# A change to a kernel

A Trainium2 kernel in raw Bass. Each change is traced through the code before it is run; then its result is given, and at the end why.

## The kernel

This version passes the check below. Parts that the changes do not touch are left out, as marked.

~~~python
from contextlib import ExitStack
import numpy as np
import concourse.bass as bass
from concourse import mybir
ALU = mybir.AluOpType
ACT = mybir.ActivationFunctionType
F32 = mybir.dt.float32
U32 = mybir.dt.uint32
I32 = mybir.dt.int32
AX = mybir.AxisListType.X
P = 128
NT = 32
TB = 2
NB = 4
NBLK = NT // TB
CUT = 12
NPAIR = (27, 11)
# ... lines 18 to 22 left out
CONSTS = {"ident": 128, "tri": 64, "gt": 128, "cos": 64, "sin": 64, "mg": 8, "eid": 1,
          "lt": 128, "one": 128, "jj": 2 * 27}
PARAMS = {
# ... lines 26 to 46 left out
TURNS = {
    "s1": {"dve": (10.17, 23.15, 49.37, 52.41, 54.23, 55.19, 62.92, 68, 74.46, 75.48, 83.78, 84.04),
           "pool": (-0.05, 6.78, 41.83, 43.57, 51.27, 51.27),
           "pe": (30.33, 42.57, 45.42, 45.75, 53.59, 62.13, 62.2, 63.79, 64.37, 64.44, 64.93, 74.12, 83.62, 83.75),
           "act": (39.1, 61.79, 64.76, 67.6, 67.6, 67.6, 67.63, 67.82, 69.24, 70.26)},
# ... lines 52 to 92 stand in the diff
           "pe": (17.1, 30.31, 30.98, 31.78, 52.82)},
    "s5": {"sp": (-56,),
           "pool": (-34.17, -29.5, 19.9, 19.9),
# ... lines 96 to 112 stand in the diff
    def __init__(self, sems, names):
        self.sems, self.names = sems, names.split()
        self.count = [0] * len(sems)
    def at(self, n, name):
        return self.sems[n % len(self.sems)], n // len(self.sems) * len(self.names) + self.names.index(name) + 1
    def sig(self, n, name):
        sem, value = self.at(n, name)
        self.count[n % len(self.sems)] += 1
        assert self.count[n % len(self.sems)] == value, (n, name)
        return sem, 1
class Loads:
    def __init__(self, sem, each=1):
        self.sem, self.each = sem, each
    def sig(self):
        return self.sem, 16
    def at(self, n=0):
        return self.sem, 16 * self.each * (n + 1)
class Banks:
# ... lines 131 to 135 left out
        self.place, self.before = {}, {}
    def take(self, ring, key, steps, n, name):
        banks = self.rings[ring]
        b = banks[self.turn[ring] % len(banks)]
        self.turn[ring] += 1
        self.place[key], self.before[key] = (b, self.uses[b]), self.freed[b]
        self.uses[b] += 1
        self.freed[b] = (steps, n, name)
        return self.tensors[b]
    def used(self, key):
        return self.before[key] is not None
    def empty(self, key):
        steps, n, name = self.before[key]
        return steps.at(n, name)
    def made(self, key):
        return self.full_s[self.place[key][0]], 1
    def full(self, key):
        b, k = self.place[key]
        return self.full_s[b], k + 1
    def of(self, key):
        return self.tensors[self.place[key][0]]
def weave(parts):
    at = [[start + turns[0], i] for i, (start, turns, _) in enumerate(parts)]
# ... lines 159 to 168 left out
def build(nc, t, out):
    ctx = ExitStack()
    with ctx:
        def sb(name, n, parts=P, dt=F32):
            return ctx.enter_context(nc.sbuf_tensor(name, [parts, n], dt))
        def sem(name):
            return ctx.enter_context(nc.semaphore(name))
        def steps(name, lanes, names):
            return Steps([sem(f"{name}_{i}") for i in range(lanes)], names)
        SB = {n: sb("c_" + n, w) for n, w in {**CONSTS, **PARAMS}.items()}
        EARLY = sb("EARLY", 2568 + 1024 + 2048 + 2048)
        X = sb("X", NT * 256)[:, :].rearrange("p (t c) -> p t c", t=NT)
        BIG = sb("BIG", 12448)
        acst = sb("acst", 64)
        mhalf = sb("mhalf", 8)
# ... lines 184 to 197 stand in the diff
        small = [sb(f"small{i}", 400) for i in range(4)]
        bank = Banks([ctx.enter_context(nc.psum_tensor(f"ps{i}", [P, 512], F32)) for i in range(8)],
                     [sem(f"full{i}") for i in range(8)],
                     RINGS)
        ident = SB["ident"][:, :]
# ... lines 203 to 206 left out
        convw = SB["convw"][:, :].rearrange("p (f k) -> p f k", f=4)
        kvro = SB["w_kvro"][:, :].rearrange("p (m k n) -> p m k n", m=4, k=2)
        mix = SB["mix"][:, :].rearrange("p (m k) -> p m k", m=3)
# ... lines 210 to 216 stand in the diff
        moe_r = BIG[:, 12320:12334].rearrange("p (k n) -> p k n", k=2)
# ... lines 218 to 224 stand in the diff
            def __init__(self, arena, base=0, store=None):
                self.arena, self.base, self.store, self.top = arena, base, store, 0
            def cut(self, n, parts=P):
                self.base += n
                return self.arena[0:parts, self.base - n:self.base]
# ... lines 230 to 236 left out
        l_x = [Loads(sem(f"l_x{n}")) for n in range(8)]
        l_ident, l_win = Loads(sem("l_ident")), Loads(sem("l_win"), 2)
        l_s1 = Loads(sem("l_s1"), 7)
# ... lines 240 to 252 stand in the diff
        for i in range(2):
            L = Lane(AR[i], 0, small[i])
# ... lines 255 to 271 left out
        def pe_s1(e, n):
# ... lines 273 to 319 left out
            for i in range(TB):
                for b in range(2):
                    ts = slice(i * P + 64 * b, i * P + 64 * b + 64)
# ... lines 323 to 332 left out
            e.matmul(ps[:, :], SB["gt"][:, :], L.Gh.rearrange("p t f n -> p (t f n)"), start=True, stop=True,
                     skip_group_check=True).then_inc(*bank.made(k("L")))
# ... lines 335 to 341 left out
            for f in range(4):
                for i in range(TB):
                    for b in range(2):
                        rows, c0 = slice(64 * b, 64 * b + 64), i * 256 + f * 64
                        m = e.matmul(ys[b][:, c0:c0 + 64], L.xt[rows, i, f, :], L.Gh[rows, i, f, :], start=True, stop=True,
                                     skip_group_check=True)
                        if f == 3 and i == 1:
                            m.then_inc(*bank.made(k(f"y{b}")))
            for i in range(TB):
# ... lines 351 to 357 left out
                for f in range(4):
                    m = e.matmul(ps[:, 0:256], L.xt[:, i, f, :], w_out[:, f, :], start=f == 0, stop=f == 3,
                                 skip_group_check=True)
# ... lines 361 to 371 left out
        def dve_s1(e, n):
            L, k, t0 = s1[n % 2], lambda g: ("s1", n, g), n * TB
# ... lines 374 to 398 left out
            for g in range(2):
                e.wait_ge(*bank.full(k(f"c{g}")))
                for f in (2 * g, 2 * g + 1):
                    src = bank.of(k(f"c{g}"))[:, f % 2 * 256:f % 2 * 256 + 256]
# ... lines 403 to 484 left out
        def pool_s1(e, n):
            L, k, t0 = s1[n % 2], lambda g: ("s1", n, g), n * TB
# ... lines 487 to 519 left out
        pr = []
# ... lines 521 to 601 left out
        for i, base in enumerate((AR[2], BIG)):
# ... lines 603 to 606 left out
            pm, pt = L.cut(1024), L.cut(1024)
# ... lines 608 to 630 left out
        def pe_s2(e, n):
# ... lines 632 to 708 left out
            def project(i):
# ... lines 710 to 713 left out
                for q in range(8):
                    m = e.matmul(ps[:, 0:256], L.qT[:, q, i * P:i * P + P], Bw[:, q, :], start=q == 0, stop=q == 7,
                                 skip_group_check=True)
# ... lines 717 to 739 left out
        def dve_s2(e, n):
            L, k, t0 = s2[n % 2], lambda g: ("s2", n, g), n * TB
# ... lines 742 to 752 left out
            def shift(i, a):
                src = bank.of(k(f"sc{i}{a}"))[:, :].rearrange("p (h l) -> p h l", h=8)
# ... lines 755 to 854 left out
        def pool_s2(e, n):
# ... lines 856 to 873 left out
            for i, g in ((0, 0), (0, 1), (1, 0), (1, 1)):
# ... lines 875 to 877 left out
                e.tensor_tensor(p, p, L.sums[i][:, 8 * g:8 * g + 8].unsqueeze(2).broadcast_to([P, 8, 64]),
                                ALU.mult).then_inc(*s2g.sig(n, f"np{i}{g}"))
        L3 = Lane(BIG, 5680)
        L3.h = L3.cut(512).rearrange("p (t c) -> p t c", t=TB)
        L3.hT = L3.cut(512).rearrange("p (k n) -> p k n", k=2)
        L3.store = sb("small_s3", 200)
        L3.norm()
        r3 = lambda n: L3.sm(TB * n).rearrange("p (t n) -> p t n", t=TB)
        L3.gl, L3.W, L3.W2, L3.t8, L3.ms, L3.t2, L3.gm, L3.mx, L3.sum = (r3(w) for w in (7, 13, 13, 8, 7, 7, 7, 1, 1))
# ... lines 887 to 897 stand in the diff
            ps = bank.take("s3", k("T"), s3a, n, "hT")
            e.wait_ge(*s3a.at(n, "h"))
            if bank.used(k("T")):
                e.wait_ge(*bank.empty(k("T")))
# ... lines 902 to 904 left out
            m.then_inc(*bank.made(k("T")))
# ... lines 906 to 916 left out
        def dve_s3(e, n):
            L, k, t0 = L3, lambda g: ("s3", n, g), n * TB
# ... lines 919 to 934 left out
            e.tensor_tensor(L.W[:, :, 0:7], L.gl[:, :, :], bc("gb"), ALU.add).then_inc(*sig("W"))
# ... lines 936 to 941 left out
            e.tensor_tensor(L.ms[:, :, :], L.W2[:, :, 0:7], L.W[:, :, 0:7], ALU.not_equal).then_inc(*sig("ms"))
            e.wait_ge(*at("ms"))
            e.tensor_copy(MS[:, :, t0:t0 + TB], L.ms.rearrange("p t e -> p e t")).then_inc(*sig("MS"))
# ... lines 945 to 947 left out
            e.tensor_tensor(L.gm[:, :, :], L.gm[:, :, :], L.t2[:, :, :], ALU.add).then_inc(*sig("gm1"))
            e.wait_ge(*at("gm1"))
            e.tensor_reduce(L.mx[:, :, 0], L.gm[:, :, :], AX, ALU.max).then_inc(*sig("mx"))
# ... lines 951 to 954 left out
            e.wait_ge(*s3a.at(n, "ex"))
            e.tensor_reduce(L.sum[:, :, 0], L.gm[:, :, :], AX, ALU.add).then_inc(*sig("sm"))
# ... lines 957 to 963 stand in the diff
            if n >= 1:
                e.wait_ge(*l_rows.at(n - 1))
# ... lines 966 to 971 stand in the diff
            e.wait_ge(*s3v.at(n, "gs"))
            e.activation(L3.gm[:, :, :], L3.gm[:, :, :], ACT.Exp).then_inc(*s3a.sig(n, "ex"))
        def pool_s3(e, n):
            if n >= 1:
                e.wait_ge(*s3v.at(n - 1, "pr"))
            e.memset(L3.W[:, :, 7:13], 3.0e38).then_inc(*s3g.sig(n, "zw"))
# ... lines 978 to 986 left out
        parts = [Part(0, 0, CUT, NPAIR[0], 0), Part(1, CUT, NBLK, NPAIR[1], 2 * NPAIR[0])]
# ... lines 988 to 994 left out
        for A in parts:
# ... lines 996 to 1023 left out
        def dve_tables(e, p):
            A = parts[p]
            at = lambda name: tbv[p].at(0, name)
# ... lines 1027 to 1033 stand in the diff
            e.tensor_copy(tot, ps[:, 256:256 + 7 * A.w]).then_inc(*sig("tot"))
            e.wait_ge(*at("tot"))
# ... lines 1036 to 1057 left out
            e.wait_ge(*l_tab.at())
            e.tensor_tensor(le.rearrange("p (j e) -> p j e", e=7),
                            SB["jj"][:, 0:A.J].unsqueeze(2).broadcast_to([P, A.J, 7]),
                            EE.unsqueeze(1).broadcast_to([P, A.J, 7]), ALU.is_ge).then_inc(*sig("le"))
# ... lines 1062 to 1072 stand in the diff
            yield
            e.wait_ge(*at("pos"))
            e.tensor_tensor(e3(pos), e3(pos), base.unsqueeze(2).broadcast_to([P, 7, A.w]), ALU.add).then_inc(*sig("posb"))
            e.tensor_scalar(e3(tm1), ms, -1.0e6, 1.0e6, ALU.mult, ALU.add).then_inc(*sig("t1a"))
# ... lines 1077 to 1108 left out
        def pool_scatter(e, n):
# ... lines 1110 to 1114 left out
            for i in range(TB):
                for a in range(2):
                    idx = bass.IndirectOffsetOnAxis(ap=posi[:, a, TB * n + i:TB * n + i + 1], axis=0)
                    e.indirect_dma_start(hs_d[n // CUT], idx, back[n % 2][:, i, :], None).then_inc(*l_scat[n % 2].sig())
            yield
# ... lines 1120 to 1131 stand in the diff
            if n >= 2:
# ... lines 1133 to 1163 stand in the diff
                    m = e.matmul(ps[:, f * 256:f * 256 + 256], UP[:, c, f * P:f * P + P], L.hT[:, c, :], start=c == 0,
                                 stop=c == 1, skip_group_check=True)
# ... lines 1166 to 1168 left out
            e.wait_ge(*sha.at(n, "u"))
# ... lines 1170 to 1175 left out
            yield
            ps = bank.take("sh", k("d"), shv, n, "x")
# ... lines 1178 to 1194 stand in the diff
            e.wait_ge(*bank.full(k("d")))
            e.tensor_tensor(X[:, t0:t0 + TB, :], bank.of(k("d"))[:, :].rearrange("p (t n) -> p t n", t=TB),
# ... lines 1197 to 1206 stand in the diff
                                 bias=moe_b[:, 0, 7, f:f + 1])
            m.then_inc(*sha.sig(n, "u"))
# ... lines 1209 to 1213 left out
            m.then_inc(*sha.sig(n, "zz"))
        class Experts:
            def __init__(self, A, spots):
                self.A, self.lanes, self.name = A, [], f"ex{A.p}"
                for arena, at in spots:
                    L = Lane(arena, at)
                    L.h, L.hT = (L.cut(512).rearrange("p (q c) -> p q c", q=2) for _ in range(2))
                    L.W = [L.cut(1024)] + [L.cut(1024) if at + 3072 <= 5680 else staged[:, :]]
                    L.z, L.uT = L.hT, L.h
                    self.lanes.append(L)
                k = self.k = len(spots)
                self.v = steps(f"exv{A.p}", k, "w z d")
                self.a = steps(f"exa{A.p}", k, "hT uT g")
                self.l_in = [Loads(sem(f"l_in{A.p}{i}")) for i in range(k)]
                self.l_out = [Loads(sem(f"l_out{A.p}{i}")) for i in range(k)]
            def stored(self, e):
                for i in range(self.k):
# ... lines 1231 to 1237 stand in the diff
            ex = exs[p]
# ... lines 1239 to 1252 left out
        def pe_experts(e, n, p):
# ... lines 1254 to 1280 left out
            yield
            if n == 0:
# ... lines 1283 to 1289 stand in the diff
            e.wait_ge(*ex.v.at(n, "z"))
            e.wait_ge(*bank.empty(k("d")))
# ... lines 1292 to 1298 stand in the diff
            ex = exs[p]
# ... lines 1300 to 1302 left out
            if n == 0 and p == 0:
                e.wait_ge(*l_up.at())
                e.wait_ge(*l_gate.at())
            if n < ex.k and p == 0:
                e.wait_ge(*(s1v.at(NBLK - 2 + n, "x1") if n < 2 else s2v.at(NBLK - 2, "x1")))
            if n < ex.k and p == 1:
                e.wait_ge(*exs[0].v.at(NPAIR[0] - 1, "d"))
                for i in range(2):
# ... lines 1311 to 1326 stand in the diff
            L, k = ex.lanes[n % ex.k], lambda g: (ex.name, n, g)
            e.wait_ge(*bank.full(k("hT")))
            e.activation(L.hT[:, :, :], bank.of(k("hT"))[:, :].rearrange("p (q c) -> p q c", q=2),
                         ACT.Copy).then_inc(*ex.a.sig(n, "hT"))
# ... lines 1331 to 1393 left out
        def dve_s4(e, n):
            L, k, t0 = L4, lambda g: ("s4", n, g), n * TB
# ... lines 1396 to 1491 left out
        def pool_s4(e, n):
            L, t0 = L4, n * TB
# ... lines 1494 to 1639 left out
        def dve_s5(e, n):
            L, k, t0 = L5, lambda g: ("s5", n, g), n * TB
# ... lines 1642 to 1704 left out
        def pool_s5(e, n):
            L, t0 = L5, n * TB
# ... lines 1707 to 1710 left out
            else:
                e.wait_ge(*shv.at(NBLK - 1, "x"))
                e.wait_ge(*exs[0].l_out[1].at((NPAIR[0] - 2) // 4))
# ... lines 1714 to 1717 left out
            for i in range(TB):
# ... lines 1719 to 1725 stand in the diff
                e.wait_ge(*s1v.at(n, "x1"))
                e.wait_ge(*s2v.at(n, "x1"))
            for dst, src in ((WG, t["wg"].rearrange("p (k n) -> p k n", k=2)), (MW, t["mw"].rearrange("p (k n) -> p k n", k=2)),
                             (GW, t["gw"].rearrange("p (k n) -> p k n", k=2))):
                e.dma_start(dst, src).then_inc(*l_ffn.sig())
# ... lines 1731 to 1734 left out
        def pe_ffn(e):
            for g in range(8):
# ... lines 1737 to 1741 left out
                for c in range(2):
                    m = e.matmul(ps[:, 0:352], MW[:, c, :], WG[:, c, g * 352:g * 352 + 352], start=c == 0, stop=c == 1,
                                 skip_group_check=True)
                m.then_inc(*bank.made(("ffn", g)))
                yield
        def dve_ffn(e):
# ... lines 1748 to 1750 left out
            for n in (2, 3):
                e.wait_ge(*s2v.at(NBLK - 4 + n, "x1"))
            e.tensor_copy(pf[:, 0, :], invt[:, :]).then_inc(*sig("f0"))
            e.wait_ge(*at("f0"))
            e.tensor_scalar(pf[:, 1, :], pf[:, 0, :], 0.0, 64.0, ALU.is_lt, ALU.mult).then_inc(*sig("f1"))
            e.wait_ge(*at("f1"))
            e.tensor_tensor(pf[:, 2, :], pf[:, 0, :], pf[:, 1, :], ALU.add).then_inc(*sig("f2"))
            e.wait_ge(*at("f2"))
            e.tensor_scalar(pf[:, 3, :], pf[:, 2, :], 0.0, 63.0, ALU.max, ALU.min).then_inc(*sig("f3"))
# ... lines 1760 to 1766 stand in the diff
                e.wait_ge(*bank.full(("ffn", g)))
# ... lines 1768 to 1770 left out
        s6 = []
# ... lines 1772 to 1787 left out
        s6v = steps("s6v", 2, "stat aggr var nm mx sb sm rc pn t80 mr0 t81 mr1 we weT gs nz fl fm fs fsum frc so soT "
                    + " ".join(" ".join(f"ag{i}{g}" for g in range(8)) + f" x{i}" for i in range(TB)))
# ... lines 1790 to 1796 stand in the diff
            ps = bank.take("s5", k("T"), s6a, n, "hT")
            e.wait_ge(*s6a.at(n, "h"))
            e.wait_ge(*bank.empty(k("T")))
# ... lines 1800 to 1802 left out
            m.then_inc(*bank.made(k("T")))
# ... lines 1804 to 1818 left out
            for i in range(TB):
                m = e.transpose(ps[0:64, i * P:i * P + P], L.we[:, i, :], ident)
            m.then_inc(*bank.made(k("we")))
# ... lines 1822 to 1832 stand in the diff
            ps = bank.take("s5", k("so"), s6v, n, "soT")
# ... lines 1834 to 1838 left out
            for i in range(TB):
                ts = slice(i * P, i * P + P)
                for b in range(2):
# ... lines 1842 to 1848 left out
                    for q in range(4):
                        rows, ps = slice(32 * q, 32 * q + 32), bank.of(k(f"u{i}{4 * b + q}"))
                        e.matmul(ps[:, 0:352], L.soT[rows, ts], MG[rows, b, :], start=True, stop=False,
                                 skip_group_check=True)
# ... lines 1853 to 1880 left out
        def dve_s6(e, n):
            L, k, t0 = s6[n % 2], lambda g: ("s6", n, g), n * TB
# ... lines 1883 to 1890 left out
            src = bank.of(k("r"))[:, 0:128].rearrange("p (t n) -> p t n", t=TB)
# ... lines 1892 to 1894 left out
            e.tensor_tensor(L.sc[:, :, :], src, L.mx.unsqueeze(2).broadcast_to([P, TB, 64]), ALU.subtract).then_inc(*sig("sb"))
# ... lines 1896 to 1908 left out
            e.wait_ge(*at("mr1"))
            e.tensor_tensor(L.we[:, :, :], L.sc[:, :, :], L.we[:, :, :], ALU.subtract).then_inc(*sig("we"))
            yield
            e.wait_ge(*bank.full(k("we")))
            e.tensor_copy(L.weT, bank.of(k("we"))[0:64, 0:256]).then_inc(*sig("weT"))
            yield
            f3 = bank.of(k("f"))[:, 0:128].rearrange("p (a i) -> p a i", i=8)
            g3 = lambda w: w[:, :, :].rearrange("p t (g i) -> p (t g) i", i=8)
            bc = lambda w: w.unsqueeze(2).broadcast_to([P, TB * 8, 8])
            e.wait_ge(*bank.full(k("f")))
            e.tensor_reduce(L.s8[0], f3, AX, ALU.add).then_inc(*sig("gs"))
            e.tensor_scalar(g3(L.nz), f3, 0.0, -1e9, ALU.is_equal, ALU.mult).then_inc(*sig("nz"))
# ... lines 1921 to 1957 left out
        def act_s6(e, n):
# ... lines 1959 to 1972 left out
            for i in range(TB):
# ... lines 1974 to 1980 left out
                for c in range(3):
# ... lines 1982 to 1986 left out
                    e.activation(L.AT[:, 4 * c:4 * c + w, :], bank.of(k(f"at{i}{c}"))[:, 0:w * P].rearrange(
                        "p (k n) -> p k n", k=w), ACT.Copy).then_inc(*sig(f"at{i}{c}"))
# ... lines 1989 to 1994 stand in the diff
            for i in range(TB):
# ... lines 1996 to 2002 left out
        def sp_first(e):
            for load, names in ((l_ident, ("ident",)), (l_win, ("w_in", "nscale")),
                                (l_s1, ("convw", "convb", "dskip", "alog", "dtb", "tri", "gt")), (l_wout, ("w_out",)),
                                (l_rope, ("cos", "sin")), (l_mix, ("mix", "tdf"))):
                for name in names:
                    dst = {"w_in": EARLY[:, 0:2568], "w_out": EARLY[:, 2568:3592]}.get(name)
# ... lines 2009 to 2022 stand in the diff
                slots, every = hs_d[p].rearrange("(j p) c -> p j c", p=P), (18, 22)[p]
                for c in range(0, 2 * NPAIR[p], every):
                    e.dma_start(slots[:, c:c + every, :], zrow[:, :].unsqueeze(1).broadcast_to([P, every, 256])
# ... lines 2026 to 2037 stand in the diff
            sig = lambda name: v0.sig(0, name)
            e.memset(mhalf[:, :], -0.5).then_inc(*sig("half"))
            e.wait_ge(*l_win.at())
            for c in range(2):
                e.tensor_scalar(w_in[:, c, :], w_in[:, c, :], SB["nscale"][:, c:c + 1], None, ALU.mult).then_inc(*sig(f"win{c}"))
            e.wait_ge(*a0.at(0, "alog"))
            e.tensor_scalar(acst[:, 4:8], acst[:, 0:4], -1.0, None, ALU.mult).then_inc(*sig("aneg"))
            yield
            e.wait_ge(*l_mix.at())
            e.tensor_scalar(om[:, :], SB["mix"][:, :], -1.0, 1.0, ALU.mult, ALU.add).then_inc(*sig("om"))
            e.wait_ge(*a0.at(0, "tdf"))
            e.tensor_scalar(tdn, acst[:, 12:14], -1.0, None, ALU.mult).then_inc(*sig("tdn"))
            e.wait_ge(*at("tdn"))
            e.wait_ge(*g0.at(0, "z65"))
# ... lines 2052 to 2057 stand in the diff
            e.wait_ge(*l_mix.at())
# ... lines 2059 to 2065 stand in the diff
            e.wait_ge(*v0.at(0, "tdb"))
            e.memset(td65v[:, :, :, 0:1], NEG).then_inc(*g0.sig(0, "neg"))
# ... lines 2068 to 2123 left out
    same = (i[:, None] // 64) == (i[None, :] // 64)
# ... lines 2125 to 2141 left out
def kernel(**inputs):
# ... lines 2143 to 2148 left out
    def rep(v):
        return np.broadcast_to(v.reshape(1, -1), (128, v.size))
    L0 = lambda n: a["L0_" + n]
    L1 = lambda n: a["L1_" + n]
    ar = dict(constants())
# ... lines 2154 to 2180 left out
    ar["wo"] = L0("xattn_Wo").reshape(256, 16, 128)[:, stacked].transpose(2, 1, 0)
    up = np.concatenate([L0("ffn_Wup"), L0("ffn_Wsu")[None]])
# ... lines 2183 to 2193 stand in the diff
    mixes = np.stack([L1("attn_time_mix_key"), L1("attn_time_mix_value"), L1("attn_time_mix_receptance")])
    ar["mix"] = mixes.reshape(3, 2, 128).transpose(2, 0, 1).reshape(128, 6)
# ... lines 2196 to 2200 left out
    mw = np.zeros((2, 128, 4, 4, 8), np.float32)
    mw[:, :, :, 0:2, :] = L1("ffn_mask_up_w").transpose(1, 0, 2).reshape(2, 128, 2, 4, 8).transpose(0, 1, 3, 2, 4)
# ... lines 2203 to 2210 stand in the diff
        arrays["in_" + name] = v
        aps[name] = nc.dram_tensor("in_" + name, v.shape, mybir.dt.from_np(v.dtype), kind="ExternalInput").ap()
# ... lines 2213 to 2216 left out
~~~

## The check

Each version is built for the chip and then run in the instruction-level simulator with its race detector on. The run must end, and the outputs must be finite and agree with the reference within bounds. A version can fail by a data race, a semaphore race, a deadlock, NaN or inf, wrong values, a read of memory that it has not written, or a refusal by the build. The simulator fills memory that was never written with NaN and refuses most reads of bytes that still belong to an earlier tile.

## Change 1, to the kernel above

~~~diff
--- before.py
+++ after.py
@@ -52,41 +52,39 @@
     "s2": {"sp": (-40.43,),
            "dve": (1.6, 8.04, 37.32, 38.42, 38.42, 39.02, 51.59, 53.59, 57.63, 64.09, 66.16, 87.13),
            "pool": (-22.05, -16.91, 18.16, 18.71, 45.1, 50.66),
-           "act": (7.7, 14.64, 14.64, 24.82, 25.22, 30.98, 36.25, 44.16, 46.92, 51.54, 52.43, 56.13, 56.13, 56.13,
-            77.24, 77.83, 84.67),
-           "pe": (11.04, 11.62, 16.55, 18.83, 28.95, 30.31, 36.36, 46.52, 46.85, 47.26, 52.41, 60.56, 71.93, 73.39,
-            81.34, 86.7)},
+           "act": (7.7, 14.64, 14.64, 24.82, 25.22, 30.98, 36.25, 44.16, 46.92, 51.54, 52.43, 56.13, 56.13, 56.13, 77.24, 77.83, 84.67),
+           "pe": (11.04, 11.62, 16.55, 18.83, 28.95, 30.31, 36.36, 46.52, 46.85, 47.26, 52.41, 60.56, 71.93, 73.39, 81.34, 86.7)},
     "s3": {"dve": (-14.46, 8.39, 16.09),
            "pool": (-29.12,),
            "act": (-1.5, 7.36, 18.32),
-           "sp": (-33.13,),
+           "sp": (-33.13, -10.0),
            "pe": (0.96, 7.14)},
     "prod": {"sp": (-358.46,),
-             "pe": (6.37, 15.39, 20.95, 30.75),
-             "dve": (11.95, 22.34, 22.79),
-             "act": (28.51,)},
+           "pe": (6.37, 15.39, 20.95, 30.75),
+           "dve": (11.95, 22.34, 22.79),
+           "act": (28.51,)},
     "first": {"pool": (-55.59, -28.49),
-              "sp": (-181.56,),
-              "act": (182.83,),
-              "dve": (-359.04, -358.75)},
+           "sp": (-181.56,),
+           "act": (182.83,),
+           "dve": (-359.04, -358.75, 1430)},
     "x": {"sp": (-451.92,)},
     "tables": {"pool": (31.43,),
-               "pe": (46.4,),
-               "dve": (53.56, 56.83)},
+           "pe": (46.4,),
+           "dve": (53.56, 56.83)},
     "scatter": {"sp": (117.16,),
-                "pool": (150.18,)},
+           "pool": (150.18,)},
     "shared": {"sp": (-44.28,),
-               "pe": (-0.19, -0.19, 7.07, 15.55, 29.56),
-               "dve": (7.93, 22.68, 34.99),
-               "act": (3.95, 11.08, 19.81)},
+           "pe": (7.07, 15.55, 29.56),
+           "dve": (22.68, 34.99),
+           "act": (11.08, 19.81)},
     "experts": {"sp": (-30.76, 0.14),
-                "pe": (10.6, 14.84, 22.73, 30.8),
-                "act": (13.25, 20.42, 28.51),
-                "dve": (8.58, 27.96, 35.86)},
+           "pe": (10.6, 14.84, 22.73, 30.8),
+           "act": (13.25, 20.42, 28.51),
+           "dve": (8.58, 27.96, 35.86)},
     "more": {"sp": (-25.58, -3.93),
-             "pe": (6.23, 9.3, 14.27, 18.8),
-             "act": (7.14, 10.04, 16.04),
-             "dve": (1.57, 16.41, 18.86)},
+           "pe": (6.23, 9.3, 14.27, 18.8),
+           "act": (7.14, 10.04, 16.04),
+           "dve": (1.57, 16.41, 18.86)},
     "s4": {"pool": (-42.72, -7.01, -7.01, 0.32, 1.01, 2.08, 2.08, 2.08, 2.08, 2.89),
            "dve": (8.13, 20.94, 22.12, 24.36, 29.23, 35.22, 42.03, 49.08, 52.22),
            "act": (15.98, 21.66, 29.32, 33.67, 33.72, 34.16, 35.28),
@@ -96,17 +94,14 @@
            "dve": (1.09, 3.98, 13.55, 15.13, 26.03, 26.03, 58.07, 58.47),
            "pe": (7.49, 8.99, 12.99, 18.97, 23.74, 36.36, 42.27, 48.14, 50.24, 54.74, 56.1, 60.12),
            "act": (10.59, 10.78, 23.76, 37.88, 39.73, 47.5, 48.76, 54.59, 57.07, 61.59)},
-    "s6": {"dve": (-0.92, 8.42, 8.71, 16.31, 23, 28.27, 35.75, 43.93, 43.93, 51.18, 51.18, 67.86, 72.86, 74.29, 80,
-            82.17, 95.17),
+    "s6": {"dve": (-0.92, 8.42, 8.71, 16.31, 23, 28.27, 35.75, 43.93, 43.93, 51.18, 51.18, 67.86, 72.86, 74.29, 80, 82.17, 95.17),
            "pool": (-27.47,),
-           "act": (3.08, 6.26, 10.89, 28.57, 39.99, 48.93, 56.6, 57.32, 59.37, 62.32, 62.32, 74.33, 75.74, 80.97,
-            82.28, 83.4, 83.4, 87.67),
-           "pe": (2.93, 6.67, 13.68, 25.25, 34.13, 39.06, 43.36, 43.54, 46.1, 47.63, 47.77, 49.33, 51.78, 54.92, 55.9,
-            56.62, 59.89, 68.86, 71.04, 71.04, 71.04, 77.73, 77.96, 79.31, 79.47, 84.99, 84.99, 85.33, 91.52),
+           "act": (3.08, 6.26, 10.89, 28.57, 39.99, 48.93, 56.6, 57.32, 59.37, 62.32, 62.32, 74.33, 75.74, 80.97, 82.28, 83.4, 83.4, 87.67),
+           "pe": (2.93, 6.67, 13.68, 25.25, 34.13, 39.06, 43.36, 43.54, 46.1, 47.63, 47.77, 49.33, 51.78, 54.92, 55.9, 56.62, 59.89, 68.86, 71.04, 71.04, 71.04, 77.73, 77.96, 79.31, 79.47, 84.99, 84.99, 85.33, 91.52),
            "sp": (576.5, 638.87)},
     "ffn": {"sp": (-428.29, -83.04),
-            "dve": (-91.34, -82.7, 88.89, 144.58, 167.28, 177.91, 339.45, 472.69, 606.94),
-            "pe": (-115.81, -75.11, -47.23, -45.58, -19.65, -19.03, -5.18, 58.75)},
+           "dve": (-91.34, -82.7, 88.89, 144.58, 167.28, 177.91, 339.45, 472.69, 606.94),
+           "pe": (-115.81, -75.11, -47.23, -45.58, -19.65, -19.03, -5.18, 58.75)},
     "moe": {"sp": (1.5, 60, 300, 847.6, 872.9)},
 }
 class Steps:
@@ -184,14 +179,16 @@
         td65 = sb("td65", 2 * NB * 65)
         zrow = sb("zrow", 256)
         om = sb("om", 6)
-        invt = sb("invt", 64, 64, I32)
+        invt = sb("invt", 64, P, I32)
         MS = sb("MS", 224)[:, :].rearrange("p (e t) -> p e t", e=7)
-        PR = sb("PR", 256)[:, :].rearrange("p (e t) -> p e t", e=8)
+        PR = sb("PR", 224)[:, :].rearrange("p (e t) -> p e t", e=7)
         pAB = sb("pAB", 64)[:, :].rearrange("p (a t) -> p a t", a=2)
         posi = sb("posi", 64, P, U32)[:, :].rearrange("p (a t) -> p a t", a=2)
         tei = sb("tei", 2 * NJ, P, I32)[:, :].rearrange("p (a t) -> p a t", a=2)
-        bdn = sb("bdn", 256, 8)
+        BD = sb("BD", 7 * 256)
+        bsd = sb("bsd", 256)
         hd = nc.dram_tensor("rows_by_token", (NT * P, 256), F32).ap()
+        htd = nc.dram_tensor("columns_by_block", (NBLK, P, 512), F32).ap()
         hs_d = [nc.dram_tensor(f"rows_by_slot{p}", (2 * NPAIR[p] * P, 256), F32).ap() for p in range(2)]
         ys_d = [nc.dram_tensor(f"results_by_slot{p}", (2 * NPAIR[p] * P, 256), F32).ap() for p in range(2)]
         AR = [sb(f"arena{i}", 5680) for i in range(3)]
@@ -210,7 +207,7 @@
         omx = om[:, :].rearrange("p (m k) -> p m k", m=3)
         td65v = td65[:, :].rearrange("p (k b s) -> p k b s", k=2, b=NB)
         tdn, tfn = acst[:, 16:18], SB["tdf"][:, 2:4]
-        ROUTED = BIG[:, 0:10752].rearrange("p (a e n) -> p a e n", a=3, e=7)
+        ROUTED = BIG[:, 0:10752].rearrange("p (a c n) -> p a c n", a=3, c=2)
         SHARED = BIG[:, 10752:12288]
         UP, UG, UD = (SHARED[:, 512 * n:512 * n + 512].rearrange("p (k n) -> p k n", k=2) for n in range(3))
         moe_b = BIG[:, 12288:12320].rearrange("p (a e k) -> p a e k", a=2, e=8)
@@ -218,7 +215,7 @@
         WG = EARLY[:, 0:5632].rearrange("p (k n) -> p k n", k=2)
         MW = EARLY[:, 5632:5888].rearrange("p (k n) -> p k n", k=2)
         GW = EARLY[:, 5888:6016].rearrange("p (k n) -> p k n", k=2)
-        PM = EARLY[0:64, 6016:6080]
+        PM = EARLY[:, 6016:6080]
         WD = BIG[:, 0:2816].rearrange("p (k n) -> p k n", k=11)
         MG = BIG[:, 2816:3520].rearrange("p (b n) -> p b n", b=2)
         class Lane:
@@ -240,13 +237,14 @@
         l_wout = Loads(sem("l_wout"))
         l_rope, l_mix, l_invt = Loads(sem("l_rope"), 2), Loads(sem("l_mix"), 2), Loads(sem("l_invt"))
         l_prod = [Loads(sem(f"l_prod{i}"), 6) for i in range(2)]
-        l_shared, l_tab = Loads(sem("l_shared"), 6), Loads(sem("l_tab"), 6)
+        l_bias = Loads(sem("l_bias"), 2)
+        l_shared, l_tab = Loads(sem("l_shared"), 5), Loads(sem("l_tab"), 6)
         l_up, l_gate, l_down = (Loads(sem(f"l_{name}")) for name in ("up", "gate", "down"))
         l_clear = Loads(sem("l_clear"), 4)
         l_ffn, l_wd = Loads(sem("l_ffn"), 3), Loads(sem("l_wd"))
-        v0 = steps("v0", 1, "half win0 win1 aneg om tdn tda tdb")
+        v0 = steps("v0", 1, "half win0 win1 aneg om tdn tda tdb bd")
         a0 = steps("a0", 1, "alog tdf")
-        g0 = steps("g0", 1, "one z65 zrow neg")
+        g0 = steps("g0", 1, "z65 zrow neg")
         def x_ready(n):
             return l_x[n // 2].at()
         s1 = []
@@ -887,11 +885,14 @@
         s3v = steps("s3v", 1, "stat aggr var nm gl W t80 mr0 t81 mr1 ms MS t2 gm0 gm1 mx gs sm rc pr")
         s3a = steps("s3a", 1, "h hT ex")
         s3g = steps("s3g", 1, "zw rs mr")
-        l_rows = Loads(sem("l_rows"))
+        l_rows, l_cols = Loads(sem("l_rows")), Loads(sem("l_cols"))
         def sp_s3(e, n):
             e.wait_ge(*s3a.at(n, "h"))
             e.dma_start(hd[n * TB * P:(n + 1) * TB * P, :].rearrange("(t p) c -> p t c", p=P),
                         L3.h[:, :, :]).then_inc(*l_rows.sig())
+            yield
+            e.wait_ge(*s3a.at(n, "hT"))
+            e.dma_start(htd[n, :, :].rearrange("p (k n) -> p k n", k=2), L3.hT[:, :, :]).then_inc(*l_cols.sig())
             yield
         def pe_s3(e, n):
             k = lambda g: ("s3", n, g)
@@ -957,7 +958,7 @@
             e.wait_ge(*at("sm"))
             e.reciprocal(L.sum[:, :, :], L.sum[:, :, :]).then_inc(*sig("rc"))
             e.wait_ge(*at("rc"))
-            e.tensor_tensor(PR[:, 0:7, t0:t0 + TB], L.gm.rearrange("p t e -> p e t"),
+            e.tensor_tensor(PR[:, :, t0:t0 + TB], L.gm.rearrange("p t e -> p e t"),
                             L.sum[:, :, 0].unsqueeze(1).broadcast_to([P, 7, TB]), ALU.mult).then_inc(*sig("pr"))
         def act_s3(e, n):
             k = lambda g: ("s3", n, g)
@@ -966,6 +967,8 @@
             act_h(e, s3a, s3g, L3, n)
             yield
             e.wait_ge(*bank.full(k("T")))
+            if n >= 1:
+                e.wait_ge(*l_cols.at(n - 1))
             e.activation(L3.hT[:, :, :], bank.of(k("T"))[:, :].rearrange("p (k n) -> p k n", k=2),
                          ACT.Copy).then_inc(*s3a.sig(n, "hT"))
             yield
@@ -1027,7 +1030,7 @@
             sig = lambda name: tbv[p].sig(0, name)
             e3 = lambda a: a.rearrange("p (e t) -> p e t", e=7)
             te3 = lambda a: a.rearrange("p (e t) -> p t e", e=7)
-            ms, prob = MS[:, :, A.t0:A.t1], PR[:, 0:7, A.t0:A.t1]
+            ms, prob = MS[:, :, A.t0:A.t1], PR[:, :, A.t0:A.t1]
             tot, exc, pos, tm1, tm2, mxa, mxb, le, te = A.tot, A.exc, A.pos, A.tm1, A.tm2, A.mxa, A.mxb, A.le, A.te
             e.wait_ge(*bank.full(("tables", p)))
             ps = bank.of(("tables", p))
@@ -1062,11 +1065,11 @@
             e.wait_ge(*at("le"))
             e.tensor_reduce(te, le.rearrange("p (j e) -> p j e", e=7), AX, ALU.add).then_inc(*sig("te"))
             e.wait_ge(*at("te"))
-            e.tensor_scalar(te, te, 6.0, 512.0, ALU.min, ALU.mult).then_inc(*sig("tmin"))
+            e.tensor_scalar(te, te, 6.0, 256.0, ALU.min, ALU.mult).then_inc(*sig("tmin"))
             e.wait_ge(*at("tmin"))
             e.tensor_copy(tei[:, 0, A.j0:A.j0 + A.J], te).then_inc(*sig("tei0"))
             e.wait_ge(*at("tei0"))
-            e.tensor_scalar(te, te, 2.0 / 512.0, None, ALU.mult).then_inc(*sig("ts"))
+            e.tensor_scalar(te, te, 2.0 / 256.0, None, ALU.mult).then_inc(*sig("ts"))
             e.wait_ge(*at("ts"))
             e.tensor_copy(tei[:, 1, A.j0:A.j0 + A.J], te).then_inc(*sig("te_ok"))
             e.tensor_tensor(pos, exc, ps[:, 0:7 * A.w], ALU.add).then_inc(*sig("pos"))
@@ -1120,12 +1123,10 @@
         sh = []
         for i in range(2):
             L = Lane(AR[i])
-            L.h = L.cut(512).rearrange("p (t c) -> p t c", t=TB)
             L.hT, L.u, L.zz = (L.cut(512).rearrange("p (k n) -> p k n", k=2) for _ in range(3))
-            L.pT = L.cut(256, 8)
             sh.append(L)
-        shv = steps("shv", 2, "pT zr x")
-        sha = steps("sha", 2, "hT u zz")
+        shv = steps("shv", 2, "zr x")
+        sha = steps("sha", 2, "u zz")
         l_sh = [Loads(sem(f"l_sh{i}")) for i in range(2)]
         def sp_shared(e, n):
             L = sh[n % 2]
@@ -1133,31 +1134,13 @@
                 e.wait_ge(*shv.at(n - 2, "x"))
             else:
                 e.wait_ge(*s1v.at(NBLK - 2 + n, "x1"))
-            e.wait_ge(*l_rows.at(n))
-            e.dma_start(L.h[:, :, :], hd[n * TB * P:(n + 1) * TB * P, :].rearrange("(t p) c -> p t c", p=P)
-                        ).then_inc(*l_sh[n % 2].sig())
+            e.wait_ge(*l_cols.at(n))
+            e.dma_start(L.hT[:, :, :], htd[n, :, :].rearrange("p (k n) -> p k n", k=2)).then_inc(*l_sh[n % 2].sig())
             yield
         def pe_shared(e, n):
-            L, k, t0 = sh[n % 2], lambda g: ("sh", n, g), n * TB
-            ps = bank.take("sh", k("T"), sha, n, "hT")
+            L, k = sh[n % 2], lambda g: ("sh", n, g)
+            ps = bank.take("sh", k("u"), sha, n, "u")
             e.wait_ge(*l_sh[n % 2].at(n // 2))
-            e.wait_ge(*bank.empty(k("T")))
-            for c in range(2):
-                for i in range(TB):
-                    m = e.transpose(ps[:, c * 256 + i * P:c * 256 + i * P + P], L.h[:, i, c * P:c * P + P], ident)
-            m.then_inc(*bank.made(k("T")))
-            yield
-            ps = bank.take("sh", k("pT"), shv, n, "pT")
-            e.wait_ge(*s3v.at(n, "pr"))
-            if n == 0:
-                e.wait_ge(*g0.at(0, "one"))
-            e.wait_ge(*bank.empty(k("pT")))
-            for i in range(TB):
-                m = e.transpose(ps[0:8, i * P:i * P + P], PR[:, :, t0 + i], ident)
-            m.then_inc(*bank.made(k("pT")))
-            yield
-            ps = bank.take("sh", k("u"), sha, n, "u")
-            e.wait_ge(*sha.at(n, "hT"))
             e.wait_ge(*bank.empty(k("u")))
             for f in range(2):
                 for c in range(2):
@@ -1178,17 +1161,12 @@
             e.wait_ge(*shv.at(n, "zr"))
             e.wait_ge(*bank.empty(k("d")))
             for i in range(TB):
-                e.matmul(ps[:, i * 256:i * 256 + 256], L.pT[:, i * P:i * P + P], bdn[:, :], start=True, stop=False,
-                         skip_group_check=True)
                 for c in range(2):
-                    m = e.matmul(ps[:, i * 256:i * 256 + 256], L.zz[:, c, i * P:i * P + P], UD[:, c, :], start=False,
+                    m = e.matmul(ps[:, i * 256:i * 256 + 256], L.zz[:, c, i * P:i * P + P], UD[:, c, :], start=c == 0,
                                  stop=c == 1, skip_group_check=True)
             m.then_inc(*bank.made(k("d")))
         def dve_shared(e, n):
             L, k, t0 = sh[n % 2], lambda g: ("sh", n, g), n * TB
-            e.wait_ge(*bank.full(k("pT")))
-            e.tensor_copy(L.pT, bank.of(k("pT"))[0:8, 0:256]).then_inc(*shv.sig(n, "pT"))
-            yield
             e.wait_ge(*sha.at(n, "zz"))
             e.tensor_tensor(L.zz[:, :, :], L.zz[:, :, :], L.u[:, :, :], ALU.mult).then_inc(*shv.sig(n, "zr"))
             yield
@@ -1197,10 +1175,6 @@
                             X[:, t0:t0 + TB, :], ALU.add).then_inc(*shv.sig(n, "x"))
         def act_shared(e, n):
             L, k = sh[n % 2], lambda g: ("sh", n, g)
-            e.wait_ge(*bank.full(k("T")))
-            e.activation(L.hT[:, :, :], bank.of(k("T"))[:, :].rearrange("p (k n) -> p k n", k=2),
-                         ACT.Copy).then_inc(*sha.sig(n, "hT"))
-            yield
             e.wait_ge(*bank.full(k("u")))
             for f in range(2):
                 m = e.activation(L.u[:, f, :], bank.of(k("u"))[:, f * 256:f * 256 + 256], ACT.Identity,
@@ -1231,7 +1205,7 @@
                     e.wait_ge(*self.l_out[i].at((self.A.pairs - 1 - i) // self.k))
             def rows(self, d, n):
                 return d[self.A.p][2 * n * P:2 * n * P + 2 * P, :].rearrange("(q p) c -> p q c", q=2)
-        exs = [Experts(parts[0], ((AR[0], 2304), (AR[1], 2304), (AR[2], 0))),
+        exs = [Experts(parts[0], ((AR[0], 1536), (AR[1], 1536), (AR[2], 0))),
                Experts(parts[1], ((AR[2], 0), (AR[2], 3072)))]
         pe_reg, act_reg, dve_reg = {}, {}, {}
         def sp_experts(e, n, p):
@@ -1283,7 +1257,7 @@
                 e.wait_ge(*tbv[p].at(0, "te_ok"))
             for q in range(2):
                 j = ex.A.j0 + 2 * n + q
-                pe_reg[j] = e.value_load(tei[0:1, 0, j:j + 1], min_val=0, max_val=3072)
+                pe_reg[j] = e.value_load(tei[0:1, 0, j:j + 1], min_val=0, max_val=1536)
             if n == 0 and p == 0:
                 e.wait_ge(*l_down.at())
             ps = bank.take(ex.name, k("d"), ex.v, n, "d")
@@ -1292,7 +1266,7 @@
             for q in range(2):
                 for c in range(2):
                     m = e.matmul(ps[:, q * 256:q * 256 + 256], L.z[:, q, c * P:c * P + P],
-                                 BIG[:, bass.ds(pe_reg[ex.A.j0 + 2 * n + q] + (3584 + c * 256), 256)], start=c == 0,
+                                 BIG[:, bass.ds(pe_reg[ex.A.j0 + 2 * n + q] + (3584 + c * 1792), 256)], start=c == 0,
                                  stop=c == 1, skip_group_check=True)
             m.then_inc(*bank.made(k("d")))
         def dve_experts(e, n, p):
@@ -1311,16 +1285,22 @@
                     e.wait_ge(*l_scat[i].at((NBLK - 1 - (1 - i)) // 2))
             for q in range(2):
                 j = ex.A.j0 + 2 * n + q
-                dve_reg[j] = e.value_load(tei[0:1, 0, j:j + 1], min_val=0, max_val=3072)
-                for a, w0 in ((0, 7168), (1, 0)):
-                    m = e.tensor_copy(L.W[q][:, a * 512:a * 512 + 512], BIG[:, bass.ds(dve_reg[j] + w0, 512)])
+                dve_reg[j] = e.value_load(tei[0:1, 0, j:j + 1], min_val=0, max_val=1536)
+                for a, from_ in ((0, 2), (1, 0)):
+                    m = e.tensor_copy(L.W[q][:, a * 512:a * 512 + 512].rearrange("p (c n) -> p c n", c=2),
+                                      ROUTED[:, from_, :, bass.ds(dve_reg[j], 256)])
             m.then_inc(*ex.v.sig(n, "w"))
             yield
             e.wait_ge(*ex.a.at(n, "g"))
             e.tensor_tensor(L.z[:, :, :], L.z[:, :, :], L.uT[:, :, :], ALU.mult).then_inc(*ex.v.sig(n, "z"))
             yield
+            if n == 0 and p == 0:
+                e.wait_ge(*v0.at(0, "bd"))
             e.wait_ge(*bank.full(k("d")))
-            e.tensor_copy(L.h[:, :, :], bank.of(k("d"))[:, :].rearrange("p (q c) -> p q c", q=2)).then_inc(*ex.v.sig(n, "d"))
+            for q in range(2):
+                m = e.tensor_tensor(L.h[:, q, :], bank.of(k("d"))[:, q * 256:q * 256 + 256],
+                                    BD[:, bass.ds(dve_reg[ex.A.j0 + 2 * n + q], 256)], ALU.add)
+            m.then_inc(*ex.v.sig(n, "d"))
             yield
         def act_experts(e, n, p):
             ex = exs[p]
@@ -1719,7 +1699,7 @@
                 yield
                 e.wait_ge(*s5v.at(n, f"O{i}"))
                 e.tensor_tensor(X[:, t0 + i, :], X[:, t0 + i, :], L.O[i], ALU.add).then_inc(*sig(f"xa{i}"))
-        pf = EARLY[0:64, 6080:6336].rearrange("p (a n) -> p a n", a=4)
+        pf = EARLY[:, 6080:6336].rearrange("p (a n) -> p a n", a=4)
         ffv = steps("ffv", 1, "f0 f1 f2 f3 pm " + " ".join(f"mg{g}" for g in range(8)))
         def sp_ffn(e):
             for n in (NBLK - 2, NBLK - 1):
@@ -1760,7 +1740,7 @@
             e.wait_ge(*at("f3"))
             e.wait_ge(*l_ffn.at())
             e.wait_ge(*l_tab.at())
-            e.tensor_scalar(PM, pf[:, 3, :], SB["eid"][0:64, 0:1], None, ALU.is_equal).then_inc(*sig("pm"))
+            e.tensor_scalar(PM, pf[:, 3, :], SB["eid"][:, 0:1], None, ALU.is_equal).then_inc(*sig("pm"))
             exs[1].stored(e)
             for g in range(8):
                 yield
@@ -1790,7 +1770,7 @@
         s6a = steps("s6a", 2, "h hT ex fe " + " ".join(" ".join(f"sg{i}{g}" for g in range(8))
                                                      + f" at{i}0 at{i}1 at{i}2" for i in range(TB)))
         s6g = steps("s6g", 2, "rs mr")
-        s6z = steps("s6z", 2, "zero")
+        s6z = steps("s6z", 2, "rest zero")
         l_res = Loads(sem("l_res"), NT)
         def pe_s6(e, n):
             L, k = s6[n % 2], lambda g: ("s6", n, g)
@@ -1822,11 +1802,13 @@
             yield
             ps = bank.take("s5", k("f"), s6v, n, "fl")
             e.wait_ge(*s6v.at(n, "weT"))
+            if n < 2:
+                e.wait_ge(*s6z.at(n, "rest"))
             if n == 0:
                 e.wait_ge(*ffv.at(0, "mg7"))
             e.wait_ge(*bank.empty(k("f")))
             for i in range(TB):
-                m = e.matmul(ps[:, 64 * i:64 * i + 64], L.weT[:, i * P:i * P + P], PM, start=True, stop=True,
+                m = e.matmul(ps[:, 64 * i:64 * i + 64], L.soT[:, i * P:i * P + P], PM, start=True, stop=True,
                              skip_group_check=True)
             m.then_inc(*bank.made(k("f")))
             yield
@@ -1989,6 +1971,7 @@
         def pool_s6(e, n):
             pool_rs(e, s6v, s6g, s6[n % 2], n)
             if n < 2:
+                e.memset(s6[n].soT[64:128, :], 0.0).then_inc(*s6z.sig(n, "rest"))
                 e.memset(s6[n].so.rearrange("p t n -> p (t n)"), 0.0).then_inc(*s6z.sig(n, "zero"))
             yield
         def sp_s6(e, n):
@@ -2009,14 +1992,16 @@
                     e.dma_start(SB[name][:, :] if dst is None else dst, t[name]).then_inc(*load.sig())
             yield
         def sp_moe(e):
-            for dst, src in ((SHARED, t["moe_w"][:, 7, :]), (moe_r, t["moe_r"]), (moe_b, t["moe_b"]),
-                             (SB["rb"][:, :], t["rb"]), (SB["gb"][:, :], t["gb"]), (bdn[:, :], t["bdn"])):
+            for dst, src in ((SHARED, t["moe_s"]), (moe_r, t["moe_r"]), (moe_b, t["moe_b"]),
+                             (SB["rb"][:, :], t["rb"]), (SB["gb"][:, :], t["gb"])):
                 e.dma_start(dst, src).then_inc(*l_shared.sig())
             yield
             for name in ("lt", "one", "jj", "mg", "eid", "w_kvro"):
                 e.dma_start(SB[name][:, :], t[name]).then_inc(*l_tab.sig())
             e.dma_start(invt[:, :], t["invt"]).then_inc(*l_invt.sig())
-            e.dma_start(ROUTED[:, 2, :, :], t["moe_w"][:, 0:7, 0:512]).then_inc(*l_up.sig())
+            for dst, name in ((BD, "bdn"), (bsd, "bsd")):
+                e.dma_start(dst[:, :], t[name]).then_inc(*l_bias.sig())
+            e.dma_start(ROUTED[:, 2, :, :], t["moe_w"][:, 0, :, :]).then_inc(*l_up.sig())
             yield
             e.wait_ge(*g0.at(0, "zrow"))
             for p in range(2):
@@ -2026,12 +2011,12 @@
                                 ).then_inc(*l_clear.sig())
             yield
             e.wait_ge(*s2v.at(NBLK - 1, "x1"))
-            e.dma_start(ROUTED[:, 0, :, :], t["moe_w"][:, 0:7, 512:1024]).then_inc(*l_gate.sig())
+            e.dma_start(ROUTED[:, 0, :, :], t["moe_w"][:, 1, :, :]).then_inc(*l_gate.sig())
             yield
             e.wait_ge(*s3v.at(NBLK - 1, "gl"))
             e.wait_ge(*l_rows.at(NBLK - 1))
             e.wait_ge(*tbv[0].at(0, "pB"))
-            e.dma_start(ROUTED[:, 1, :, :], t["moe_w"][:, 0:7, 1024:1536]).then_inc(*l_down.sig())
+            e.dma_start(ROUTED[:, 1, :, :], t["moe_w"][:, 2, :, :]).then_inc(*l_down.sig())
             yield
         def dve_first(e):
             at = lambda name: v0.at(0, name)
@@ -2052,6 +2037,10 @@
             for c, name in enumerate(("tda", "tdb")):
                 e.tensor_scalar(td65v[:, c, :, 1:65], td65v[:, c, :, 1:65], tdn[:, c:c + 1], None, ALU.add).then_inc(*sig(name))
             yield
+            e.wait_ge(*l_bias.at())
+            b3 = BD[:, :].rearrange("p (e n) -> p e n", e=7)
+            e.tensor_tensor(b3, b3, bsd[:, :].unsqueeze(1).broadcast_to([P, 7, 256]), ALU.add).then_inc(*sig("bd"))
+            yield
         def act_first(e):
             e.wait_ge(*l_s1.at())
             e.activation(acst[:, 0:4], SB["alog"][:, :], ACT.Exp).then_inc(*a0.sig(0, "alog"))
@@ -2059,7 +2048,6 @@
             e.activation(acst[:, 12:14], SB["tdf"][:, 0:2], ACT.Exp).then_inc(*a0.sig(0, "tdf"))
             yield
         def pool_first(e):
-            e.memset(PR[:, 7, :], 1.0).then_inc(*g0.sig(0, "one"))
             e.memset(td65[:, :], 0.0).then_inc(*g0.sig(0, "z65"))
             e.memset(zrow[:, :], 0.0).then_inc(*g0.sig(0, "zrow"))
             yield
@@ -2183,11 +2171,12 @@
     ga = np.concatenate([L0("ffn_Wgate"), L0("ffn_Wsg")[None]])
     dn = np.concatenate([L0("ffn_Wdown"), L0("ffn_Wsd")[None]])
     w = np.stack([up, ga, dn]).reshape(3, 8, 2, 128, 256)
-    ar["moe_w"] = w.transpose(3, 1, 0, 2, 4).reshape(128, 8, 1536)
+    ar["moe_w"] = w[:, 0:7].transpose(3, 0, 2, 1, 4).reshape(128, 3, 2, 1792)
+    ar["moe_s"] = w[:, 7].transpose(2, 0, 1, 3).reshape(128, 1536)
     bb = np.stack([np.concatenate([L0("ffn_bup"), L0("ffn_bsu")[None]]),
                    np.concatenate([L0("ffn_bgate"), L0("ffn_bsg")[None]])])
     ar["moe_b"] = bb.reshape(2, 8, 2, 128).transpose(3, 0, 1, 2)
-    ar["bdn"] = np.concatenate([L0("ffn_bdown"), L0("ffn_bsd")[None]])
+    ar["bdn"], ar["bsd"] = rep(L0("ffn_bdown")), rep(L0("ffn_bsd"))
     ar["moe_r"] = L0("ffn_Wr").reshape(2, 128, 7).transpose(1, 0, 2)
     ar["rb"] = rep(L0("ffn_br"))
     ar["gb"] = rep(L0("ffn_gate_bias"))
@@ -2203,8 +2192,8 @@
     ar["mw"] = mw.reshape(2, 128, 128).transpose(1, 0, 2).reshape(128, 256)
     ar["gw"] = L1("ffn_gate_w").reshape(64, 2, 128).transpose(2, 1, 0).reshape(128, 128)
     ar["wd"] = L1("ffn_down_proj_w").transpose(0, 2, 1).reshape(11, 128, 256).transpose(1, 0, 2).reshape(128, 2816)
-    ar["invt"] = np.broadcast_to(L1("ffn_inv_map").reshape(1, 64), (64, 64))
-    nc = bacc.Bacc("TRN2", target_bir_lowering=False, num_devices=1)
+    ar["invt"] = np.broadcast_to(L1("ffn_inv_map").reshape(1, 64), (128, 64))
+    nc = bacc.Bacc("TRN2", target_bir_lowering=False, num_devices=1, dynamic_dma_scratch_size=8192)
     arrays, aps = {}, {}
     for name, v in ar.items():
         v = np.ascontiguousarray(v)
~~~

### Trace

1. Hunks in order.
   - `TURNS`: "s3" sp gains -10.0. "first" dve gains 1430. "shared" pe drops two turns, act and dve drop one each. The rest is layout.
   - Allocations: `invt` 64 to 128 rows, `PR` 256 to 224, `bdn` out, `BD` 1792 and `bsd` 256 in, DRAM `htd` in.
   - `ROUTED` becomes (a c n). `PM` and `pf` take 128 rows.
   - Semaphores: `l_bias` in, `l_shared` 6 to 5, `v0` gains "bd", `g0` loses "one".
   - s3: `l_cols`, a store of `L3.hT` to `htd`, and a wait in `act_s3`.
   - Tables: scale 512 to 256.
   - Shared: `h`, `pT` and both transposes go; `hT` is loaded directly.
   - Experts: base 1536, new offsets, bias added from `BD`.
   - s6: the `f` matmul reads `soT`; memset "rest".
   - `sp_moe`, `dve_first`, `pool_first`, host arrays, `dynamic_dma_scratch_size=8192`.

2. Turn counts. `sp_s3` now has two yields and two turns. `pe_shared` has u, gate and d against three turns. `act_shared` has u, zz against (11.08, 19.81). `dve_shared` has zr, x against (22.68, 34.99). `dve_first` has three yields and three turns. All agree.

3. Space. Per partition: `PR` -128 bytes, `bdn` -1024, `BD` +7168, `bsd` +1024, so +7040. The Trainium skill gives a 16 KiB descriptor scratch, and the build line asks for 8192, which returns 8192 bytes. Net is -1152 bytes. `invt` with more rows costs nothing more per partition. Is an 8 KiB ring enough for the Pool scatters? The skill says too many descriptors for the carveout can hang. Each scatter moves 128 rows per `indirect_dma_start`. No printed line gives a ring count above the capacity, so this stays a small open risk.

4. `htd` path. Write: `e.wait_ge(*s3a.at(n, "hT"))`, then the DMA, `l_cols` +16. n=0 reaches 16, n=1 reaches 32, n=15 reaches 256. Can DMA n+1's increments meet a wait for n? `act_s3` for n+1 waits `l_cols.at(n)` before writing `hT`, and DMA n+1 waits for that write. One DMA is in flight at a time, which closes the semaphore question. The same wait closes the overwrite of `L3.hT` under the store. `sp_shared` waits `l_cols.at(n)`, so the DRAM read follows the full increment, as the skill asks for two DMAs on one queue. Layout: the columns of `hT` are (k n), written and read as (k n).

5. Could the new blocking SP turn form a cycle? It waits for s3 `hT` of n, which needs `h`, the transposes and `l_cols.at(n-1)`, the last an earlier SP instruction. A cycle would need one of those engines to be held by a load that SP issues after turn -10. The starts of the parts are in omitted lines; the printed lines show no such dependence.

6. Shared lanes. `hT`, `u`, `zz` take 0:1536. Experts at 1536 take `h`, `hT`, two `W`: 1536+3072=4608, below 5680, so `at + 3072 <= 5680` gives both `W` buffers in the arena. No overlap with shared. The load of n waits `shv.at(n - 2, "x")`, which follows the matmuls that read `hT` of n-2. For n=0,1 it waits s1 "x1". A later tenant of 1536:2304 must now wait for experts: `pool_s5` waits both `shv` "x" and `exs[0].l_out[1]`, the latter only up to `at((NPAIR[0] - 2) // 4)`, which is not that lane's last store; other tenants are omitted.

7. Banks. The removed `take` calls change rotation only. `before` and `place` are recorded per bank, so `empty` follows whichever tenant came last. For "d", i=0 runs c=0 with start and c=1; i=1 then starts in the same bank. Its start clears the bits of group 0, which is already complete, so no sum is lost.

8. Weights. Host `w` is (a, e, c, p, n). `transpose(3, 0, 2, 1, 4)` gives p, a, c, e, n, reshaped (128, 3, 2, 1792). Slot 2 gets up, slot 0 gate, slot 1 down. DVE reads `ROUTED[:, from_, :, bass.ds(dve_reg[j], 256)]` with from_ 2 then 0; the register is 256e. PE reads `3584 + c * 1792 + 256e`; for e=6, c=1 the end is 3584+1792+1536+256=7168, the end of slot 1. The bias index is 256e*2/256=2e, as before. `moe_s` is p, a, c, n, matching UP, UG, UD.

9. Bias mathematics. Before, `bdn` row 7 was weighted by 1 and rows 0..6 by `PR`. Now each routed row adds bdown_e + bsd. `PR` is an exponential divided by its own sum, and the pads `memset(L3.W[:, :, 7:13], 3.0e38)` take six of the top eight, leaving two experts. If the masked terms vanish, the two probabilities sum to 1, so bsd is added once. The printed `sm`, `rc`, `pr` lines support this. Every slot row gets a bias, padding rows too, which no token gathers.

10. `BD` legality. `e.tensor_tensor` takes one PSUM and one SBUF input and writes SBUF; only one input is PSUM. `bass.ds(reg, 256)` ends at most at 1792. `BD` and `bsd` are loaded by two DMAs, and `l_bias` counts 2, value 32. The increment is on q=1 of a strict FIFO engine. `L.h` aliases `uT`, whose last reader "z" precedes the PE work that fills "d".

11. Is "bd" issued on DVE before the wait in `dve_experts`? Both are on DVE; if the weave put turn 1430 after experts n=0 third turn, DVE would wait for itself. The starts of "first" and "experts" are omitted. `sp_moe` loads gate at 847.6 and down at 872.9 in its own frame, so 1430 looks late, but the frames are not known to agree. `act_first` at 182.83 must issue ahead of s1 work near 39, or the `aneg` chain would block, so the "first" frame lies well earlier than that of s1 in plain time. This neither closes nor proves the case.

12. DVE registers now live from turn one to turn three of each pair. With three lanes in flight that is about six values; no printed limit is passed.

13. s6. `f` reads 128 rows of `soT`. Rows 0:64 must be `weT`; its definition is omitted, but it is untouched, and the kept wait on "weT" fits an alias. Rows 64:128 are memset for n<2 and awaited by "rest". For n>=2 they hold finite `soT` of n-2. `PM` there compares a value clamped to 0..63 with `eid`; if `eid` is the partition number, all are zero. DVE's rewrite of `soT` follows its wait for full "f", so it does not run under this matmul. `s6z` order "rest zero" matches issue order.

14. `pf` rows 64:128 come from `invt` 128 rows, host shape (128, 64). `PR[:, 7]` and "one" disappear together in the printed lines. `l_shared` has five DMAs for a count of 5; `l_tab` still has six.

15. No printed line yields a fault. The riskiest new access is the DVE read of `BD`, guarded by `v0` "bd", whose place in the weave depends on omitted starts; a self-wait is the leading way to fail. The `htd` round trip is closed by `e.wait_ge(*l_cols.at(n - 1))`. The forecast is a pass.

Verdict before the run: it passes the check (chance of passing: 73 in 100).

### Result

The version failed with a data race.

~~~text
RaceCondition: Single-core race (core 0)
READ(BIG) without proper synchronization with prior op WRITE(BIG) that updates l_down to 16, but this READ only waited on l_down >= 0. Both are SDMA packets (numbered per (queue, engine) ring, over the whole run, in the order their producers registered them): prior is packets on HWDGE queue of SP (qSPDynamicHW) engines 0,1,2,3,4,5,6,7,8,9,10,11,12,13,14,15 (#152 on engine 0); current is packets on HWDGE queue of SP (qSPDynamicHW) engines 0,1,2,3,4,5,6,7,8,9,10,11,12,13,14,15 (#153 on engine 0): same ring (engine 0), but no packet from #152 up to (not including) #153 carries DMB, and a bit on t [cut]
Prior Instruction I-29284 :  SP DMACopy wait:S[tbv0_0]>=34 out=[dt.float32@BIG_set+3584:[[12448, 128], [1, 3584]]] in=[dt.float32@in_moe_w_set+7168:[[10752, 128], [1, 3584]]] queue=qSPDynamicHW mode=Copy oob_is_err=True cce_op=AluOpType.bypass single_packet=False ant_dge_precooked=True  update:S[l_down]+=16
Current Instruction I-29286 :  SP DMACopy wait:S[s3a_0]>=47 out=[dt.float32@columns_by_block_set+983040:[[512, 128], [1, 512]]] in=[dt.float32@BIG_set+6192:[[12448, 128], [1, 512]]] queue=qSPDynamicHW mode=Copy oob_is_err=True cce_op=AluOpType.bypass single_packet=False ant_dge_precooked=True  update:S[l_cols]+=16
~~~

## Trying a fix

The prior access is the `l_down` load: it writes `BIG` columns 3584:7168, slot 1 of `ROUTED`. The current one stores block 15 (983040 = 15 * 65536) from `BIG` column 6192, which is `L3.hT`: base 5680 plus 512 for `L3.h`. SP issues the load first, so it may overwrite `hT` before the new store reads it. The load's guard, s3 "gl", covers the router's use of `hT` only; `l_rows` covers `L3.h`. The added second turn of `sp_s3` set this off. The reported text is cut after "a bit on t". The repair tried here puts the store ahead of the load on SP and adds a wait for its completion. The wait alone would block SP before the store it awaits. Moving the one load leaves all sixteen store turns alone. No other printed load into `BIG` overlaps `L3.hT`.

~~~diff
--- before.py
+++ after.py
@@ -103,5 +103,5 @@
            "dve": (-91.34, -82.7, 88.89, 144.58, 167.28, 177.91, 339.45, 472.69, 606.94),
            "pe": (-115.81, -75.11, -47.23, -45.58, -19.65, -19.03, -5.18, 58.75)},
-    "moe": {"sp": (1.5, 60, 300, 847.6, 872.9)},
+    "moe": {"sp": (1.5, 60, 300, 847.6, 896.1)},
 }
 class Steps:
@@ -2016,4 +2016,5 @@
             e.wait_ge(*s3v.at(NBLK - 1, "gl"))
             e.wait_ge(*l_rows.at(NBLK - 1))
+            e.wait_ge(*l_cols.at(NBLK - 1))
             e.wait_ge(*tbv[0].at(0, "pB"))
             e.dma_start(ROUTED[:, 1, :, :], t["moe_w"][:, 2, :, :]).then_inc(*l_down.sig())
~~~

The row store of block 15 must already precede the load, which waits for it. Its turn and the column store's differ by 23.13, so 872.9 plus 23.2 puts the load after both. The wait for 256 on `l_cols` then closes the overwrite. The risk is a deadlock if SP work now ahead of the load depends on `l_down`; expert results likely come later in the weave. The place of "bd" at 1430 remains open. No space changes. Chance of passing: 80 in 100.

The patched version failed with a data race.

~~~text
RaceCondition: Serialization hazard (Pool instruction with Q7 core 4 writing SBUF partitions 64-79 then Pool instruction with Q7 core 0 writing SBUF partitions 64-79): the earlier instruction is Pool instruction #601 and engine Pool is only synchronized with Pool instructions through #600 when the current instruction issues; two Q7 cores both reading, or both writing, the same 16 SBUF partitions at the same time can corrupt data and hang the Pool engine (seen on trn2 hardware). Make the Pool engine wait for the earlier instruction's completion before it issues the current one.
Earlier instruction:
I-28235 :  PL TensorTensor wait:S[s6g_0]>=1 out=[dt.float32@small2_set+22:[[400, 128], [1, 2]]] in=[dt.float32@small2_set+20:[[400, 128], [1, 2]], dt.float32@small2_set+18:[[400, 128], [1, 2]]] op=AluOpType.mult  update:S[s6g_0]++1
Current instruction:
[cut]
~~~

### A second try, on top of the first

The first race, between the down load and the store of block 15, is not reported any more; a fault it hid now shows. Pool instruction #601 multiplies 128 rows and raises `s6g_0`, so it is likely "mr" from `pool_rs` for n=0. The current instruction is cut away; in code order it is the added `memset` of `soT[64:128, :]`. Its operand starts at partition 64, so Q7 core 0 writes partitions 64-79, which core 4 serves in a 128-row instruction. Pool has waited only through #600. The same slip follows: the `so` memset covers 128 rows again, with no wait for "rest". A repair needs completion waits before both memsets. Clearing all of `soT` instead would need an ordering with DVE's "weT". The other printed memsets of this change start at partition 0.

~~~diff
--- before.py
+++ after.py
@@ -1972,5 +1972,7 @@
             pool_rs(e, s6v, s6g, s6[n % 2], n)
             if n < 2:
+                e.wait_ge(*s6g.at(n, "mr"))
                 e.memset(s6[n].soT[64:128, :], 0.0).then_inc(*s6z.sig(n, "rest"))
+                e.wait_ge(*s6z.at(n, "rest"))
                 e.memset(s6[n].so.rearrange("p t n -> p (t n)"), 0.0).then_inc(*s6z.sig(n, "zero"))
             yield
~~~

Each core works in order, so the completion of "mr" covers every earlier Pool compute instruction, and the wait for "rest" protects the `so` memset and all that follows. Both waits name increments already issued on Pool, so they add no cycle. Counts and space stay the same. The increment of "zero" now follows completion of "rest". What remains is a later fault: the former tenant of `soT` rows 64:128, or the values read there. Chance of passing: 80 in 100.

The patched version passed the check.

The run confirms the patched version in the check; it was not run on a chip. The patch cures both faults. No run tested the turn, the `l_cols` wait or either Pool wait alone. It gives up the overlap on Pool between "mr" and the first `memset` and between the two `memset`s, and it issues the down load later. The first try's remark that expert results likely come later in the weave rests on left-out starts. The second message is cut before its current instruction, so naming the `memset` of `soT[64:128, :]` is inferred from the cores, the partitions and the code order, and the run that passed agrees. No message reports the `so` memset; its wait follows from the same rule. Clearing all rows of `soT`, with DVE's "weT" waiting for "rest", is another place to mend.

## Why change 1 failed

The down weights must not replace `L3.hT` before its last reader is done, and that rule decides the first race. Before the change PE alone read `hT` there, so "gl", with `l_rows` for `L3.h`, was enough.

A chip would be harmed too: `htd` block 15 could receive weights, in whole or in part. The Trainium skill says that one queue does not order a DMA's read after an earlier DMA's write.

The second fault has its own rule. In a Pool compute instruction the Q7 cores are counted from the operand's start partition, and consecutive Pool instructions are no barrier between cores. Where a changed start makes different cores write, or read, the same 16 partitions, or makes one core read what another wrote, a wait for completion or an explicit drain must stand between.

The trace in hindsight. Step 4 went wrong. It said that the wait in `act_s3` "closes the overwrite of `L3.hT` under the store", assuming that ACT's next write was the only one. After block 15 there is no next block. Step 8 computed that slot 1 ends at 7168 but did not compare its range with `L3 = Lane(BIG, 5680)`.

Step 15 repeated the error by naming the `act_s3` wait as what closes the round trip. Its claim that no printed line yields a fault is false too: the printed waits of `sp_moe` do not include the new store, and the printed `memset` of `soT` rows 64:128 stands behind `pool_rs` and before a `memset` of `so` without a wait on either side. Step 5 looked at the new SP turn only for a cycle, not for its place beside `sp_moe`.

Step 13 checked who reads `soT` and in which order "rest" and "zero" are issued, but not which Q7 core writes each partition. The slice `soT[64:128, :]` showed the shifted start.

The self-wait on "bd" feared in step 11 did not occur in the patched version, which keeps those lines.

To carry over. When a change adds a DMA that reads an on-chip buffer, list every later writer of those bytes, weight loads into an overlapping arena included, and check that each is issued after the new DMA and is ordered after its read, as the patch does here with a wait for its completion. When it adds a Pool instruction that starts at another partition than its neighbours, work out which core serves each group of 16 partitions, and check for a completion wait or an explicit drain on each side where two different cores touch the same group.
